# A change to a kernel

A Trainium2 kernel in Tile for eight cores. Each change is traced through the code before it is run; then its result is given, and at the end why.

## The inputs

From the reference program:

~~~python
kernel_name = 'mk_vit_tower_d1_tok_img768_r4_17024e'
~~~

The reference program's inputs, by name, type and shape, before any split over the cores:

~~~text
x: bfloat16 [16, 3, 96, 96]
L0_tok_ln_weight: bfloat16 [3840]
L0_tok_ln_bias: bfloat16 [3840]
L0_tok_proj_weight: bfloat16 [192, 3840]
L0_tok_proj_bias: bfloat16 [192]
L0_attn_w_qkv: bfloat16 [192, 2304]
L0_attn_scale: bfloat16 [12]
L0_attn_w_out: bfloat16 [768, 192]
L0_attn_b_out: bfloat16 [192]
L0_ffn_Ws: bfloat16 [192, 9]
L0_ffn_bs: bfloat16 [9]
L0_ffn_W1: bfloat16 [9, 192, 768]
L0_ffn_b1: bfloat16 [9, 768]
L0_ffn_W2: bfloat16 [9, 768, 192]
L0_ffn_b2: bfloat16 [9, 192]
~~~

## The kernel

This version passes the check below. Parts that the changes do not touch are left out, as marked.

~~~python
from concourse import bass, mybir
F32 = mybir.dt.float32
BF = mybir.dt.bfloat16
U32 = mybir.dt.uint32
AF = mybir.ActivationFunctionType
ALU = mybir.AluOpType
AX = mybir.AxisListType
CORES = ("core_a", "core_b", "hbm")
SHIFTS = ((0, 0), (0, -1), (0, 1), (-1, 0), (1, 0))
T = 72
BIG = 1.0e30
def input_shard_spec():
    return {
        "x": (CORES, None, None, None),
        "L0_tok_proj_weight": (CORES, None),
        "L0_tok_proj_bias": (CORES,),
    }
def kernel(tc, ins, outs):
    nc = tc.nc
    pool = tc.sbuf_pool(name="sbuf", bufs=1)
    psum = tc.psum_pool(name="psum", bufs=2)
    hpool = tc.sbuf_pool(name="hp", bufs=9)
    with pool as sb, psum as pp, hpool as hp:
        with tc.manual_schedule():
            _body(tc, nc, ins, outs, sb, pp, hp)
def _body(tc, nc, ins, outs, sb, pp, hp):
    out = outs[0]
    def bank(tag, shape, dt, name):
        return pp.tile(shape, dt, name=name, tag=tag, bufs={"h": 3, "y": 2, "m": 2, "d": 1}[tag])
    onesp = sb.tile([1, 168], BF, name="onesp")
    nc.gpsimd.memset(onesp[:], 0.0)
    nc.gpsimd.memset(onesp[:, 37:109].rearrange("p (a b) -> p a b", b=18)[:, :, 1:17], 1.0)
    ones = sb.tile([1, 128], BF, name="ones")
    nc.gpsimd.memset(ones[:], 1.0)
    wz = sb.tile([128, 512], BF, name="wz")
    nc.vector.memset(wz[:].bitcast(F32), 0.0)
    idle = [bank("d", [128, 512], F32, "psw")]
    def warm(n):
        for _ in range(n):
            nc.tensor.matmul(idle[0][:], lhsT=wz[:, 0:128], rhs=wz[:], start=True, stop=True)
# ... lines 41 to 47 stand in the diff
    scb = sb.tile([128, 12], BF, name="scb")
    def bc24(v):
# ... lines 50 to 83 stand in the diff
                            fill=0.0, base=0, channel_multiplier=1)
    perm = sb.tile([72, 72], BF, name="perm")
# ... lines 86 to 94 stand in the diff
    nc.gpsimd.memset(xb1[:].bitcast(F32), 0.0)
    stb = sb.tile([96, 3], BF, name="stb")
    e01 = sb.tile([108, 3], BF, name="e01")
    nc.gpsimd.memset(stb[:], 0.0)
    nc.gpsimd.memset(e01[:], 0.0)
    nc.gpsimd.memset(e01[:, 0:2], 1.0)
    e10 = sb.tile([1, 3], BF, name="e10")
    nc.gpsimd.memset(e10[:], 0.0)
    nc.gpsimd.memset(e10[:, 2:3], 1.0)
    every2 = sb.tile([128, 8, 24], BF, name="every2")
    nc.gpsimd.memset(every2[:].rearrange("p r d -> p (r d)").bitcast(F32), 0.0)
    epst = sb.tile([T, 1], F32, name="epst")
    nc.gpsimd.memset(epst[:], 1e-5)
    nc.scalar.preload_act_table_set("natural_log_exp_and_others")
    for i in range(2):
        nc.scalar.copy(qb[:, i].rearrange("p b c d -> p (b c d)"), wz[:])
    def at(dy, dx):
        o = 1 + (1 - dy) * 18 - dx
        return slice(o, o + 128)
    cnt = sb.tile([108, 1], BF, name="cnt")
    psc = bank("m", [128, 512], F32, "psc")
    for s, (dy, dx) in enumerate(SHIFTS):
        nc.tensor.matmul(psc[:, 0:1], lhsT=onesp[:, at(dy, dx)], rhs=ones[:, 0:1],
                         start=(s == 0), stop=(s == 4))
    warm(7)
    nc.vector.tensor_copy(cnt[:], psc[0:108, 0:1])
    inner = wl[:, 37:109, :].rearrange("p (a b) c -> p a b c", b=18)[:, :, 1:17, :].rearrange("p a b c -> p a (b c)")
# ... lines 122 to 156 stand in the diff
    for g in range(2):
# ... lines 158 to 200 stand in the diff
    wsb = sb.tile([65, 9], BF, name="wsb")
    b2 = sb.tile([128, 192], BF, name="b2")
    oht = sb.tile([128, 2, T], BF, name="oht")
# ... lines 204 to 210 stand in the diff
    nc.sync.dma_start(out=obias[:], in_=ins["L0_attn_b_out"][:].unsqueeze(0))
    w1a = [sb.tile([128, 3, 768], BF, name=f"w1a{i}") for i in range(3)]
    w1b = [sb.tile([65, 3, 768], BF, name=f"w1b{i}") for i in range(3)]
    w2 = [sb.tile([128, 3, 3, 384], BF, name=f"w2{i}") for i in range(3)]
    for i in range(3):
        es = slice(3 * i, 3 * i + 3)
        nc.sync.dma_start(out=w1a[i][:], in_=ins["L0_ffn_W1"][es, 0:128, :].rearrange("e k f -> k e f"))
        nc.sync.dma_start(out=w1b[i][0:64], in_=ins["L0_ffn_W1"][es, 128:192, :].rearrange("e k f -> k e f"))
        nc.sync.dma_start(out=w1b[i][64:65], in_=ins["L0_ffn_b1"][es, :].unsqueeze(0))
        if i == 0:
            nc.sync.dma_start(out=wsa[:], in_=ins["L0_ffn_Ws"][0:128, :])
            nc.sync.dma_start(out=wsb[0:64, :], in_=ins["L0_ffn_Ws"][128:192, :])
            nc.sync.dma_start(out=wsb[64:65, :], in_=ins["L0_ffn_bs"][:].unsqueeze(0))
            nc.sync.dma_start(out=b2[0:9, :], in_=ins["L0_ffn_b2"][:, :])
    for i in range(3):
        for k in range(3):
            nc.sync.dma_start(out=w2[i][:, k], in_=ins["L0_ffn_W2"][3 * i + k, :, :].rearrange(
                "(a p s) d -> p a (s d)", a=3, s=2))
    dga = sb.tile([108, 4, 36], BF, name="dga")
    dgm = sb.tile([108, 36], BF, name="dgm")
    rep = sb.tile([108, 108], BF, name="rep")
    nc.gpsimd.memset(dga[:], 0.0)
    nc.gpsimd.memset(dgm[:], 0.0)
    nc.gpsimd.memset(rep[:], 0.0)
    for g in range(3):
        nc.gpsimd.affine_select(out=dga[:], in_=dga[:], pattern=[[0, 4], [-1, 36]], compare_op=ALU.not_equal,
# ... lines 237 to 243 stand in the diff
    eio = sb.tile([128, 8, T], BF, name="eio")
    nc.gpsimd.iota(eio[:], pattern=[[1, 8], [0, T]], base=1, channel_multiplier=0, allow_small_or_imprecise_dtypes=True)
    pio = sb.tile([128, 1], F32, name="pio")
    nc.gpsimd.iota(pio[:], pattern=[[0, 1]], base=0, channel_multiplier=1, allow_small_or_imprecise_dtypes=True)
    nc.gpsimd.memset(pio[0:1, :], -1.0)
    nc.gpsimd.tensor_tensor(out=i2[:], in0=ident[:, 0:64], in1=ident[:, 64:128], op=ALU.add)
    nc.gpsimd.memset(oht[:].rearrange("p a t -> p (a t)").bitcast(F32), 0.0)
# ... lines 251 to 291 stand in the diff
    nc.vector.scalar_tensor_tensor(out=h1[:], in0=psa[0:T, 0:192], scalar=r0[:], in1=s2[:], op0=ALU.mult, op1=ALU.add)
    def layernorm_t(h, name, xl_out):
        bs = sb.tile([T, 6], F32, name=name + "bs")
        mv = sb.tile([T, 2], F32, name=name + "mv")
        nc.vector.bn_stats(bs[:], h[:])
        nc.vector.bn_aggr(mv[:], bs[:])
        r = rstd_of(mv[:, 1:2], name + "r")
        if name == "ln2":
            nc.scalar.preload_act_table_set("gelu_and_others")
        xl = sb.tile([T, 192], BF, name=name + "xl")
        nc.vector.tensor_scalar(out=xl[:], in0=h[:], scalar1=mv[:, 0:1], scalar2=r[:], op0=ALU.subtract, op1=ALU.mult)
        if name == "ln2":
            for i, t in enumerate((h2h, h2l)):
                for po, cols in ((poa, slice(0, 128)), (pob, slice(128, 192))):
                    for u in range(2):
                        nc.tensor.matmul(po[:, u, :], lhsT=pair(ident[0:T, 0:T], u), rhs=t[:, cols],
                                         start=(i == 0 and u == 0), stop=False)
        pt0 = bank("m", [128, 128], BF, name + "pt0")
        pt1 = bank("m", [128, 128], BF, name + "pt1")
        nc.tensor.transpose(pt0[:, 0:T], xl[:, 0:128], ident[0:T, 0:T])
        nc.tensor.transpose(pt1[0:64, 0:T], xl[:, 128:192], ident[0:T, 0:T])
        return pt0, pt1
    warm(8)
    pt0, pt1 = layernorm_t(h1, "ln1", None)
    def pitch(t):
        return t.rearrange("p (b n) -> p b n", b=2)[:, :, 0:36]
    nc.vector.tensor_copy(pitch(xa1[:]), pt0[:, 0:T].rearrange("p (b n) -> p b n", b=2))
    nc.scalar.copy(pitch(xb1[0:64, :]), pt1[0:64, 0:T].rearrange("p (b n) -> p b n", b=2))
    psq = [bank("h", [128, 2, 2, T], F32, f"psq{i}") for i in range(2)]
    psq2 = bank("h", [128, 2, T], F32, "psq2k"), bank("m", [128, 2, T], F32, "psq2q")
# ... lines 322 to 328 stand in the diff
                                     rhs=pitch(xx[:]), start=(k == 0 and n == 0 and (part == 0 or i == 2)),
                                     stop=(k == 1 and n == 1 and (part == 1 or i == 2)))
    vt = sb.tile([100, 768], BF, name="vt")
    psv = [bank("d", [128, 512], F32, "psv0")]
    def values(hf):
        cols = slice(1536 + 384 * hf, 1536 + 384 * hf + 384)
        nc.tensor.matmul(psv[hf][0:100, 0:384], lhsT=xa1[:, 0:100], rhs=wqa[:, cols], start=True, stop=False)
        nc.tensor.matmul(psv[hf][0:100, 0:384], lhsT=xb1[:, 0:100], rhs=wqb[:, cols], start=False, stop=True)
    def ev_v(hf):
        nc.scalar.copy(vt[:, 384 * hf:384 * hf + 384], psv[hf][0:100, 0:384])
    values(0)
    psd = [bank("y", [128, 4, 36], F32, f"psd{b}") for b in range(2)]
    for b in range(2):
        nc.tensor.matmul(psd[b][:], lhsT=ident[0:108, :], rhs=dga[:], start=True, stop=False)
    kt = sb.tile([128, 6, T], BF, name="kt")
    def ev_q(i, e, eng):
        p = slice(64 * e, 64 * e + 64)
        if i < 2:
            eng(qa[p, 2 * i:2 * i + 2, :, 36 * e:36 * e + 36],
                psq[i][p, 1].rearrange("p m (b t) -> p m b t", b=2))
        else:
# ... lines 350 to 367 stand in the diff
    def dots_a(o, m, b, **kw):
        nc.tensor.matmul(o, lhsT=qa[:, m, b, :],
                         rhs=kt[:, m, 36 * b:36 * b + 36], **kw)
    def dots_b(o, m, b, **kw):
        nc.tensor.matmul(o, lhsT=qb[:, m // 2, m % 2, b, :], rhs=kt[:, 4 + m // 2, 36 * b:36 * b + 36],
                         **kw)
    for m in range(4):
        dots_a(psd[0][:, m, :], m, 0, start=False, stop=False)
    for m in range(4):
        dots_b(psd[0][:, m, :], m, 0, start=False, stop=(m == 3))
    for b in range(2):
        for m in range(4):
            dots_b(psp[:, b, :], m, b, start=False, stop=False)
        for m in range(4):
            dots_a(psp[:, b, :], m, b, start=False, stop=(b == 1 and m == 3))
    for m in range(4):
        dots_a(psd[1][:, m, :], m, 1, start=False, stop=False)
    for m in range(4):
        dots_b(psd[1][:, m, :], m, 1, start=False, stop=(m == 3))
    spb = sb.tile([108, 2, 36], BF, name="spb")
    seM = sb.tile([108, 2, 36], F32, name="seM")
    nc.scalar.mul(spb[:], psp[0:108], 1.0 / 12.0)
    pse = bank("m", [108, 2, 36], F32, "pse")
    nc.tensor.matmul(pse[:], lhsT=ident[0:108, 0:108], rhs=dgm[:].unsqueeze(1).to_broadcast([108, 2, 36]),
                     start=True, stop=False)
    nc.tensor.matmul(pse[:], lhsT=rep[:], rhs=spb[:], start=False, stop=True)
    nc.scalar.copy(seM[:], pse[:])
    psv.append(bank("h", [128, 512], F32, "psv1"))
    values(1)
    idle[0] = bank("d", [128, 512], F32, "psw2")
    m8 = sb.tile([108, 2, 4, 8], F32, name="m8")
    nd2 = sb.tile([108, 2, 4, 36], F32, name="nd2")
    z = sb.tile([108, 2, 4, 36], F32, name="z")
    mx = sb.tile([108, 2, 4], F32, name="mx")
    ex = sb.tile([108, 2, 4, 36], BF, name="ex")
    sm = sb.tile([108, 2, 4], F32, name="sm")
    rs = sb.tile([108, 2, 4], F32, name="rs")
    at = sb.tile([108, 2, 4, 36], BF, name="at")
    def top(b):
        for m in range(4):
            nc.vector.max(m8[:, b, m, :], psd[b][0:108, m, :])
    def drop(b):
        for m in range(4):
            nc.vector.match_replace(nd2[:, b, m, :], m8[:, b, m, :], psd[b][0:108, m, :], BIG)
    def shift(b, m):
        nc.vector.tensor_tensor_reduce(z[:, b, m, :], nd2[:, b, m, :], seM[:, b, :], 1.0, 1.0e37,
                                       ALU.add, ALU.min, accum_out=mx[:, b, m:m + 1])
    z2 = sb.tile([108, 4, 36], F32, name="z2")
    def exps(lo):
        m = slice(lo, lo + 2)
        nc.vector.tensor_tensor(out=z2[:, m], in0=z[:, 1, m], in1=mx[:, 1, m].unsqueeze(2).to_broadcast([108, 2, 36]),
                                op=ALU.subtract)
        nc.scalar.activation(ex[:, 1, m], z2[:, m], AF.Exp, scale=-1.0)
    def sums(lo):
        nc.vector.tensor_reduce(sm[:, 1, lo:lo + 2], ex[:, 1, lo:lo + 2], axis=AX.X, op=ALU.add)
    def inv(b, m):
        nc.vector.reciprocal(rs[:, b, m], sm[:, b, m])
    def norm(b, m):
        n = m.stop - m.start
        nc.vector.tensor_tensor(out=at[:, b, m], in0=ex[:, b, m],
                                in1=rs[:, b, m].unsqueeze(2).to_broadcast([108, n, 36]), op=ALU.mult)
    top(0)
    drop(0)
    top(1)
    for m in range(4):
        shift(0, m)
        nc.scalar.activation(ex[:, 0, m, :], z[:, 0, m, :], AF.Exp, scale=-1.0, bias=mx[:, 0, m:m + 1],
                             accum_out=sm[:, 0, m:m + 1])
    drop(1)
    shift(1, 0)
    shift(1, 1)
    shift(1, 2)
    exps(0)
    shift(1, 3)
    exps(2)
    ev_v(1)
    inv(0, slice(0, 4))
    sums(0)
    norm(0, slice(0, 4))
    inv(1, slice(0, 2))
    sums(2)
    norm(1, slice(0, 2))
    inv(1, slice(2, 4))
    norm(1, slice(2, 4))
    warm(6)
    att = sb.tile([100, 4, 3, 36], BF, name="att")
    pstt = bank("h", [128, 4, 108], BF, "pstt0"), bank("y", [128, 2, 108], BF, "pstt1"), bank("y", [128, 2, 108], BF, "pstt2")
    avt = sb.tile([128, 6, T], BF, name="avt")
    pso = bank("m", [128, 512], F32, "pso")
    nc.tensor.matmul(pso[0:T, 0:192], lhsT=ones[:, 0:T], rhs=obias[:], start=True, stop=False)
    for m in range(4):
        nc.tensor.transpose(pstt[0][0:36, m, :], at[:, 0, m, :], ident[0:108, 0:108])
    for n in range(2):
        A(att[0:36, 2 * n:2 * n + 2].rearrange("p m g t -> p m (g t)"), pstt[0][0:36, 2 * n:2 * n + 2])
    for m in range(4):
        nc.tensor.transpose(pstt[1 + m // 2][64:100, m % 2, :], at[:, 1, m, :], ident[0:108, 0:108])
        if m % 2:
            V(att[64:100, m - 1:m + 1].rearrange("p m g t -> p m (g t)"), pstt[1 + m // 2][64:100])
    psav = [[bank(t, [128, 3, 36], F32, f"psav{n}{b}") for b, t in enumerate(("h", "hy"[n]))] for n in range(2)]
    for n, js in enumerate(((0, 1, 4), (2, 3, 5))):
        for b in range(2):
            p = slice(64 * b, 64 * b + 36)
            for k, j in enumerate(js):
# ... lines 471 to 475 left out
            (A, V)[b](avt[:, 3 * n:3 * n + 3, 36 * b:36 * b + 36], psav[n][b][:])
    for k, j in enumerate((0, 1, 4, 2, 3, 5)):
        nc.tensor.matmul(pso[0:T, 0:192], lhsT=avt[:, k, :], rhs=wo[:, j, :], start=False, stop=(k == 5))
    h2 = sb.tile([T, 192], F32, name="h2")
    nc.vector.tensor_tensor(out=h2[:], in0=h1[:], in1=pso[0:T, 0:192], op=ALU.add)
# ... lines 481 to 486 left out
    poa = bank("y", [36, 2, 128], F32, "poa")
    pob = bank("y", [36, 2, 64], F32, "pob")
    warm(5)
# ... lines 490 to 494 left out
    psr = bank("m", [128, 512], F32, "psr")
    hts = {}
    def up(e):
        i, k = divmod(e, 3)
        psh = bank("h", [128, 6, T], F32, "psh")
        for w, xx in ((w1a[i], xa2), (w1b[i], xb2)):
# ... lines 501 to 503 left out
            for c in range(6):
                a, s = divmod(c, 2)
                nc.tensor.matmul(psh[:, c, :], lhsT=w[:, k, slice(256 * a + s, 256 * a + 256, 2)], rhs=xx[:],
# ... lines 507 to 527 left out
    psl = bank("m", [128, T], F32, "psl")
    nc.tensor.matmul(psl[:], lhsT=lif[:].to_broadcast([T, 128]), rhs=ident[0:T, 0:T], start=True, stop=True)
    nc.vector.tensor_copy(lrow[:], psl[:])
    gb = sb.tile([128, 8, T], BF, name="gb")
    nc.vector.tensor_tensor(out=gb[:], in0=lrow[:].unsqueeze(1).to_broadcast([128, 8, T]), in1=eio[:], op=ALU.is_equal)
    hgs = {0: hts[0]}
    def mask(e):
        hgs[e] = hp.tile([128, 6, T], BF, name="hg")
        nc.vector.tensor_tensor(out=hgs[e][:], in0=hts[e][:],
                                in1=gb[:, e - 1, :].unsqueeze(1).to_broadcast([128, 6, T]), op=ALU.mult)
# ... lines 538 to 546 left out
    nc.vector.tensor_scalar(out=om[:], in0=th[:], scalar1=-1.0, scalar2=1.0, op0=ALU.mult, op1=ALU.add)
# ... lines 548 to 552 left out
    nc.vector.tensor_reduce(rsum[:], le[:], axis=AX.X, op=ALU.add)
    nc.vector.tensor_scalar(out=oht[:, 1, :], in0=lrow[:], scalar1=pio[:], scalar2=None, op0=ALU.is_equal)
    nc.vector.tensor_scalar(out=lsum[:], in0=rsum[:], scalar1=2.0, scalar2=-9.0, op0=ALU.mult, op1=ALU.add)
# ... lines 556 to 560 left out
    nc.vector.tensor_scalar(out=qr[:], in0=lif[:], scalar1=0.0, scalar2=pr[:], op0=ALU.not_equal, op1=ALU.mult)
# ... lines 562 to 572 left out
    psya = [bank(t, [128, T], F32, f"psya{n}") for n, t in enumerate("dm")]
# ... lines 574 to 580 left out
    psq = bank("h", [128, T], F32, "psqr")
    for t in (qrh, qrl):
        nc.tensor.matmul(psq[:], lhsT=t[:].to_broadcast([T, 128]), rhs=ident[0:T, 0:T], start=t is qrh, stop=t is qrl)
    pgb = sb.tile([128, 2, T], F32, name="pgb")
    nc.vector.tensor_scalar(out=pgb[:, 0], in0=psq[:], scalar1=-1.0, scalar2=1.0, op0=ALU.mult, op1=ALU.add)
    nc.vector.tensor_copy(pgb[:, 1], psq[:])
    psyb = [bank("h", [128, T], F32, f"psyb{n}") for n in range(2)]
# ... lines 588 to 597 left out
    for k, ps in ((0, psya), (1, psyb)):
        for n in range(2):
            ys[k, n] = sb.tile([128, T], BF, name=f"ys{k}{n}")
            nc.vector.tensor_tensor(out=ys[k, n][:], in0=ps[n][:], in1=pgb[:, n, :], op=ALU.mult)
    for k, po, idn in ((0, poa, ident), (1, pob, i2)):
# ... lines 603 to 605 left out
    nc.scalar.copy(res[:, :, 0:128], poa[:])
    nc.scalar.copy(res[:, :, 128:192], pob[:])
# ... lines 608 to 610 left out
    with tc.collective(replica_groups=[list(range(8))], shared_outs=[fin[:]], sems=2) as cc:
        parts = (slice(0, 22), slice(22, 36))
        for p, sem in zip(parts, cc.sems):
            cc.remote_dma_broadcast_einops(fin[p], resf[p], remote_sem=sem, repeat="R p f -> S p R f")
        for p, sem in zip(parts, cc.sems):
            cc.wait_inc(sem, 16, acquire=[fin[p]])
    for p in parts:
        nc.sync.dma_start(out=ov[p], in_=fin[p])
~~~

## The check

Each version is built for the chip and then run in the instruction-level simulator with its race detector on. The run must end, and the outputs must be finite and agree with the reference within bounds. A version can fail by a data race, a semaphore race, a deadlock, NaN or inf, wrong values, a read of memory that it has not written, or a refusal by the build. The simulator fills memory that was never written with NaN and refuses most reads of bytes that still belong to an earlier tile. Tile gives a tile its slot at its first write; tiles of one tag take their slots in the order in which the code first writes them, while other ready work may be reordered; a deadlock over slots is found when the kernel is built.

## Change 1, to the kernel above

~~~diff
--- before.py
+++ after.py
@@ -41,7 +41,7 @@
     wn = sb.tile([96, 960], BF, name="wn")
     lw = sb.tile([96, 960], BF, name="lw")
     lb = sb.tile([96, 960], BF, name="lb")
-    xa = sb.tile([72, 10, 98], BF, name="xa")
+    xa = sb.tile([72, 8, 98], BF, name="xa")
     wqkv = ins["L0_attn_w_qkv"]
     wqa = sb.tile([128, 2304], BF, name="wqa")
     wqb = sb.tile([128, 2304], BF, name="wqb")
@@ -50,34 +50,25 @@
         return v[:].rearrange("(g j) -> g j", g=4).unsqueeze(0).to_broadcast([24, 4, 960])
     nc.gpsimd.memset(xa[:, :, 0:1], 0.0)
     nc.gpsimd.memset(xa[:, :, 97:98], 0.0)
-    nc.gpsimd.memset(xa[:, 0, :], 0.0)
-    nc.gpsimd.memset(xa[:, 9, :], 0.0)
     xg = ins["x"][:, :, :, :].rearrange("b c y x -> (b c y) x").rearrange("(p u) x -> p u x", u=8)
     nc.sync.dma_start(out=wn[:], in_=ins["L0_tok_proj_weight"][:, :].rearrange("d (g j) -> (d g) j", g=4))
     nc.sync.dma_start(out=lw[:], in_=bc24(ins["L0_tok_ln_weight"]))
+    nc.sync.dma_start(out=xa[:, :, 1:97], in_=xg)
     nc.sync.dma_start(out=lb[:], in_=bc24(ins["L0_tok_ln_bias"]))
-    nc.sync.dma_start(out=xa[:, 1:9, 1:97], in_=xg)
-    nc.sync.dma_start(out=xa[1:72, 0, 1:97], in_=xg[0:71, 7, :])
-    nc.sync.dma_start(out=xa[0:71, 9, 1:97], in_=xg[1:72, 0, :])
+    nc.sync.dma_start(out=wqa[:, 0:768], in_=wqkv[0:128, 0:768])
+    nc.sync.dma_start(out=wqa[:, 768:1536], in_=wqkv[0:128, 768:1536])
+    nc.sync.dma_start(out=wqb[0:64, 0:1536], in_=wqkv[128:192, 0:1536])
     nc.sync.dma_start(out=scb[:], in_=ins["L0_attn_scale"][:].unsqueeze(0).to_broadcast([128, 12]))
     pbias = sb.tile([1, 24], BF, name="pbias")
     nc.sync.dma_start(out=pbias[:], in_=ins["L0_tok_proj_bias"][:].unsqueeze(0))
-    nc.sync.dma_start(out=wqa[:, 0:1536], in_=wqkv[0:128, 0:1536])
     wlf = sb.tile([96, 2520], BF, name="wl")
     nc.vector.memset(wlf[:].bitcast(F32), 0.0)
     wl = wlf[:].rearrange("p (a b) -> p a b", b=15)
     qa = sb.tile([128, 4, 2, 128], BF, name="qa")
     qb = sb.tile([128, 2, 2, 2, 128], BF, name="qb")
     nc.vector.memset(qa[:].rearrange("p a b c -> p (a b c)").bitcast(F32), 0.0)
-    mine = sb.tile([108, 288], BF, name="mine")
+    mine = [sb.tile([108, 96], BF, name=f"mine{c}") for c in range(3)]
     mine2 = sb.tile([3, 24], BF, name="mstat")
-    edge = sb.tile([72, 2, 6], F32, name="edge")
-    nc.gpsimd.memset(edge[:], 1.0)
-    for i, base in enumerate((0, -11)):
-        nc.gpsimd.affine_select(out=edge[:, i, :], in_=edge[:, i, :], pattern=[[-12, 6]], compare_op=ALU.not_equal,
-                                fill=0.0, base=base, channel_multiplier=1)
-    emask = sb.tile([72, 2], F32, name="emask")
-    nc.vector.tensor_reduce(emask[:], edge[:], axis=AX.X, op=ALU.min)
     ident = sb.tile([128, 128], BF, name="ident")
     nc.gpsimd.memset(ident[:], 1.0)
     nc.gpsimd.affine_select(out=ident[:], in_=ident[:], pattern=[[-1, 128]], compare_op=ALU.is_equal,
@@ -86,9 +77,18 @@
     for q in range(2):
         nc.gpsimd.tensor_copy(perm[:, 36 * q:36 * q + 36].rearrange("p (c b h) -> p c b h", c=3, b=2),
                               ident[0:72, 0:72].rearrange("p (b c h q) -> p q c b h", b=2, c=3, q=2)[:, q])
-    selg = sb.tile([96, 24], BF, name="selg")
+    sh = sb.tile([72, 2, 72], BF, name="sh")
+    nc.vector.tensor_copy(sh[:, 0, 1:72], ident[0:72, 0:71])
+    nc.vector.tensor_copy(sh[:, 1, 0:71], ident[0:72, 1:72])
+    for i, col in ((0, 0), (1, 11)):
+        nc.vector.memset(sh[:, i, :].rearrange("p (a b) -> p a b", b=12)[:, :, col:col + 1], 0.0)
+    msb = sb.tile([T, 128], BF, name="msb")
+    nc.vector.memset(msb[:].bitcast(F32), 0.0)
+    halves = sb.tile([128, 2], BF, name="halves")
     with nc.allow_low_precision("0/1 values"):
-        nc.vector.tensor_reduce(selg[:], ident[0:96, 0:96].rearrange("p (d g) -> p d g", g=4), axis=AX.X, op=ALU.add)
+        nc.vector.tensor_reduce(halves[:], ident[:].rearrange("p (e d) -> p e d", e=2), axis=AX.X, op=ALU.add)
+    sel2 = sb.tile([128, T], BF, name="sel2")
+    nc.vector.tensor_copy(sel2[:], ident[:, 2:3].to_broadcast([128, T]))
     xa1 = sb.tile([128, 128], BF, name="xa1")
     xb1 = sb.tile([128, 128], BF, name="xb1")
     nc.gpsimd.memset(xa1[:].bitcast(F32), 0.0)
@@ -122,35 +122,34 @@
     nc.vector.tensor_tensor(out=inner,
                             in0=wn[:].rearrange("p (a b) -> p a b", a=4),
                             in1=lw[:].rearrange("p (a b) -> p a b", a=4), op=ALU.mult)
-    psg = [bank("h", [128, 512], F32, f"psg{i}") for i in range(2)]
+    psg = [bank("h", [128, 96], F32, f"psg{c}") for c in range(3)]
     def fold(c):
-        o = psg[0][:, c * 96:(c + 1) * 96] if c < 2 else psg[1][:, 0:96]
         for s, (dy, dx) in enumerate(SHIFTS):
-            nc.tensor.matmul(o, lhsT=wl[:, at(dy, dx), 3 * s + c], rhs=ident[0:96, 0:96],
+            nc.tensor.matmul(psg[c][:], lhsT=wl[:, at(dy, dx), 3 * s + c], rhs=ident[0:96, 0:96],
                              start=(s == 0), stop=(s == 4))
-    for c in range(3):
-        fold(c)
-    st = sb.tile([96, 1], F32, name="st")
-    junk = sb.tile([96, 960], BF, name="junk")
-    junk2 = sb.tile([96, 960], BF, name="junk2")
-    nc.vector.tensor_tensor(out=junk2[:], in0=wn[:], in1=lb[:], op=ALU.mult)
-    nc.scalar.activation(junk[:], junk2[:], AF.Identity, accum_out=st[:])
-    nc.scalar.copy(stb[:, 2:3], st[:])
-    xv = xa[:]
+    def ev_fold(c, eng):
+        eng(mine[c][:].rearrange("p (g d) -> p g d", g=4), psg[c][0:108, :].rearrange("p (d g) -> p g d", g=4))
+    hx = bank("m", [128, 2, 98], F32, "hx")
+    for i, row in ((0, 7), (1, 0)):
+        nc.tensor.matmul(hx[0:72, i, :], lhsT=sh[:, i, :], rhs=xa[:, row, :], start=True, stop=True)
     xw = sb.tile([72, 6, 180], BF, name="xw")
     xw4 = xw[:].rearrange("p w (u v) -> p w u v", v=18)
-    def win(u, n):
-        return bass.AP(xv.tensor, xv.offset + 98 * u, [list(xv.ap[0]), [16, 6], [98, n], [1, 18]])
-    nc.vector.tensor_copy(xw4[:, :, 1:9, :], win(1, 8))
-    for i, u in ((0, 0), (1, 9)):
-        nc.vector.tensor_scalar(out=xw4[:, :, u, :],
-                                in0=bass.AP(xv.tensor, xv.offset + 98 * u, [list(xv.ap[0]), [16, 6], [1, 18]]),
-                                scalar1=emask[:, i:i + 1], scalar2=None, op0=ALU.mult)
-    nc.vector.tensor_copy(mine[:, 0:192].rearrange("p (c g d) -> p c g d", c=2, g=4),
-                          psg[0][0:108, 0:192].rearrange("p (c d g) -> p c g d", c=2, g=4))
-    nc.vector.tensor_copy(mine[:, 192:288].rearrange("p (g d) -> p g d", g=4),
-                   psg[1][0:108, 0:96].rearrange("p (d g) -> p g d", g=4))
-    every = sb.tile([108, 8, 288], BF, name="every")
+    def win(v, n):
+        return bass.AP(v.tensor, v.offset, [list(v.ap[0]), [16, 6], [98, n], [1, 18]])
+    nc.vector.tensor_copy(xw4[:, :, 1:9, :], win(xa[:], 8))
+    nc.vector.tensor_copy(xw4[:, :, 0:10:9, :], win(hx[0:72], 2))
+    fold(0)
+    ev_fold(0, nc.scalar.copy)
+    fold(1)
+    ev_fold(1, nc.scalar.copy)
+    st = sb.tile([96, 2], F32, name="st")
+    junk2 = sb.tile([96, 960], BF, name="junk2")
+    def bias_sum(k):
+        cols = slice(480 * k, 480 * k + 480)
+        nc.vector.tensor_tensor_reduce(junk2[:, cols], wn[:, cols], lb[:, cols], 1.0, 0.0, ALU.mult, ALU.add,
+                                       accum_out=st[:, k:k + 1])
+    bias_sum(0)
+    every = [sb.tile([108, 8, 96], BF, name=f"ev{c}") for c in range(3)]
     xt = sb.tile([108, 12, T], BF, name="xt")
     xq = sb.tile([108, 12, T], BF, name="xq")
     psx = [bank("y", [128, 432], F32, f"psx{g}") for g in range(2)]
@@ -158,43 +157,52 @@
         for w in range(6):
             o = psx[g][0:108, :].rearrange("p (k w) -> p k w", w=6)[:, :, w]
             nc.tensor.matmul(o, lhsT=xw[:, w, 72 * g:72 * g + 108], rhs=perm[:], start=(w == 0), stop=(w == 5))
-    pss = bank("m", [128, 512], F32, "pss")
-    for i in range(12):
-        nc.tensor.matmul(pss[0:3, 0:24], lhsT=e01[:], rhs=mine[:, 24 * i:24 * i + 24], start=(i == 0), stop=False)
-    nc.tensor.matmul(pss[0:3, 0:24], lhsT=stb[:], rhs=selg[:], start=False, stop=False)
-    nc.tensor.matmul(pss[0:3, 0:24], lhsT=e10[:], rhs=pbias[:], start=False, stop=True)
+    fold(2)
+    warm(1)
     xt5 = xt[:].rearrange("p (q g c) t -> p q g (c t)", q=2, g=2)
     xq5 = xq[:].rearrange("p (q g c) t -> p q g (c t)", q=2, g=2)
+    nc.vector.tensor_copy(xt5[:, :, 0], psx[0][0:108, :].rearrange("p (q k) -> p q k", q=2))
+    bias_sum(1)
     nc.scalar.copy(xt5[:, :, 1], psx[1][0:108, :].rearrange("p (q k) -> p q k", q=2))
+    ev_fold(2, nc.scalar.copy)
+    nc.vector.tensor_tensor(out=xq5[:, :, 0], in0=xt5[:, :, 0], in1=xt5[:, :, 0], op=ALU.mult)
     nc.scalar.activation(xq5[:, :, 1], psx[1][0:108, :].rearrange("p (q k) -> p q k", q=2), AF.Square)
-    nc.scalar.copy(mine2[:], pss[0:3, 0:24])
-    nc.scalar.copy(wqb[0:1, 0:1], mine2[0:1, 0:1])
-    nc.vector.tensor_copy(xt5[:, :, 0], psx[0][0:108, :].rearrange("p (q k) -> p q k", q=2))
-    nc.vector.tensor_tensor(out=xq5[:, :, 0], in0=xt5[:, :, 0], in1=xt5[:, :, 0], op=ALU.mult)
-    sel2 = sb.tile([128, T], BF, name="sel2")
-    nc.vector.tensor_copy(sel2[:], ident[:, 2:3].to_broadcast([128, T]))
-    msb = sb.tile([T, 128], BF, name="msb")
-    nc.vector.memset(msb[:].bitcast(F32), 0.0)
-    halves = sb.tile([128, 2], BF, name="halves")
-    with nc.allow_low_precision("0/1 values"):
-        nc.vector.tensor_reduce(halves[:], ident[:].rearrange("p (e d) -> p e d", e=2), axis=AX.X, op=ALU.add)
-    pst = bank("m", [128, 512], F32, "pst")
-    for i in range(12):
-        nc.tensor.matmul(pst[0:T, 0:1], lhsT=xt[:, i, :], rhs=cnt[:], start=(i == 0), stop=(i == 11))
-    warm(2)
-    with tc.collective(replica_groups=[list(range(8))], shared_outs=[every[:], every2[0:3]], sems=2) as cc:
-        recv, recv2 = cc.sems
-        cc.remote_dma_broadcast_einops(every[:], mine[:], remote_sem=recv, repeat="R p f -> S p R f")
-        cc.remote_dma_broadcast_einops(every2[0:3], mine2[:], remote_sem=recv2, repeat="R p f -> S p R f")
-        cc.wait_inc(recv, 16, acquire=[every[:]])
-        cc.wait_inc(recv2, 16, acquire=[every2[0:3]])
-    nsc = sb.tile([128, 12], BF, name="nsc")
-    nc.vector.tensor_scalar(out=nsc[:], in0=scb[:], scalar1=-1.0, scalar2=None, op0=ALU.mult)
-    wsq = [sb.tile([128, 768], BF, name=f"wsq{i}") for i in range(2)]
-    def scale_q(i, eng):
-        eng.tensor_tensor(out=wsq[i][:].rearrange("p (h d) -> p h d", d=64),
-                                in0=(wqa, wqb)[i][:, 0:768].rearrange("p (h d) -> p h d", d=64),
-                                in1=nsc[:].unsqueeze(2).to_broadcast([128, 12, 64]), op=ALU.mult)
+    with nc.allow_low_precision("two halves of a sum"):
+        nc.scalar.activation(stb[:, 2:3], st[:, 0:1], AF.Identity, bias=st[:, 1:2])
+    nc.vector.tensor_copy(wqa[0:1, 1536:1537], mine[2][0:1, 0:1])
+    pst = [bank("y", [128, 512], F32, f"pst{k}") for k in range(2)]
+    psa = bank("h", [128, 512], F32, "psa")
+    def totals(k, src, g2):
+        for n, (q, c) in enumerate((q, c) for q in range(2) for c in range(3)):
+            nc.tensor.matmul(pst[k][0:T, 0:1], lhsT=src[:, 6 * q + 3 * g2 + c, :], rhs=cnt[:],
+                             start=(g2 == 0 and n == 0), stop=(g2 == 1 and n == 5))
+    def project(c, g2):
+        for g in (g2, 2 + g2):
+            nc.tensor.matmul(psa[0:T, 0:192], lhsT=xt[:, 3 * g + c, :], rhs=every[c][:, :, 24 * g:24 * g + 24],
+                             start=(c == 0 and g == 0), stop=False)
+    outs_in = [(every[c][:], mine[c][:]) for c in range(3)] + [(every2[0:3], mine2[:])]
+    pss = bank("m", [128, 512], F32, "pss")
+    with tc.collective(replica_groups=[list(range(8))], shared_outs=[o for o, _ in outs_in], sems=4) as cc:
+        def send(k):
+            cc.remote_dma_broadcast_einops(outs_in[k][0], outs_in[k][1], remote_sem=cc.sems[k], repeat="R p f -> S p R f")
+        for k in range(3):
+            send(k)
+        totals(0, xt, 0)
+        totals(0, xt, 1)
+        for c in range(3):
+            nc.tensor.matmul(pss[0:3, 0:96], lhsT=e01[:], rhs=mine[c][:], start=(c == 0), stop=False)
+        nc.tensor.matmul(pss[0:3, 0:24], lhsT=e10[:], rhs=pbias[:], start=False, stop=False)
+        nc.tensor.matmul(pss[0:3, 0:96], lhsT=stb[:],
+                         rhs=ident[0:96, 0:96].rearrange("p (d g) -> p g d", g=4), start=False, stop=True)
+        with nc.allow_low_precision("sums of four, kept in fp32 until then"):
+            nc.vector.tensor_reduce(mine2[:], pss[0:3, 0:96].rearrange("p (g d) -> p d g", g=4), axis=AX.X, op=ALU.add)
+        send(3)
+        for (o, _), sem in zip(outs_in, cc.sems):
+            cc.wait_inc(sem, 16, acquire=[o])
+    project(0, 0)
+    project(0, 1)
+    totals(1, xq, 0)
+    totals(1, xq, 1)
     obias = sb.tile([1, 192], BF, name="obias")
     wo = sb.tile([128, 6, 192], BF, name="wo")
     wsa = sb.tile([128, 9], BF, name="wsa")
@@ -204,7 +212,6 @@
     i2 = sb.tile([128, 64], BF, name="i2")
     nc.gpsimd.memset(wqb[64:128, :].bitcast(F32), 0.0)
     nc.gpsimd.memset(b2[:].bitcast(F32), 0.0)
-    nc.sync.dma_start(out=wqb[0:64, 0:1536], in_=wqkv[128:192, 0:1536])
     nc.sync.dma_start(out=wqa[:, 1536:2304], in_=wqkv[0:128, 1536:2304])
     nc.sync.dma_start(out=wqb[0:64, 1536:2304], in_=wqkv[128:192, 1536:2304])
     nc.sync.dma_start(out=wo[:], in_=ins["L0_attn_w_out"][:, :].rearrange("(j p) d -> p j d", p=128))
@@ -237,7 +244,6 @@
                                 fill=-BIG, base=-36 * g, channel_multiplier=1)
         nc.gpsimd.affine_select(out=dgm[:], in_=dgm[:], pattern=[[-1, 36]], compare_op=ALU.not_equal,
                                 fill=4.0 * BIG, base=-36 * g, channel_multiplier=1)
-    scale_q(1, nc.gpsimd)
     for g in range(-2, 3):
         nc.gpsimd.affine_select(out=rep[:], in_=rep[:], pattern=[[-1, 108]], compare_op=ALU.not_equal,
                                 fill=1.0, base=36 * g, channel_multiplier=1)
@@ -251,41 +257,39 @@
     nc.gpsimd.memset(oht[0:1, 0, :], 1.0)
     ones65 = sb.tile([65, T], BF, name="ones65")
     nc.gpsimd.memset(ones65[64:65, :], 1.0)
-    for i in range(12):
-        nc.tensor.matmul(pst[0:T, 1:2], lhsT=xq[:, i, :], rhs=cnt[:], start=(i == 0), stop=(i == 11))
-    warm(1)
-    ms = sb.tile([T, 2], F32, name="ms")
-    nc.vector.tensor_scalar(out=ms[:], in0=pst[0:T, 0:2], scalar1=1.0 / 3840.0, scalar2=None, op0=ALU.mult)
+    ms = [sb.tile([T, 1], F32, name=f"ms{k}") for k in range(2)]
     mhl = sb.tile([128, T], BF, name="mhl")
     nv = sb.tile([T, 1], F32, name="nv")
-    nc.vector.tensor_scalar(out=msb[:, 0:1], in0=ms[:, 0:1], scalar1=-1.0, scalar2=None, op0=ALU.mult)
-    nc.vector.scalar_tensor_tensor(out=nv[:], in0=ms[:, 0:1], scalar=ms[:, 0:1], in1=ms[:, 1:2],
+    nsm = sb.tile([128, 6, 2], F32, name="nsm")
+    ksc = sb.tile([128, 2], F32, name="ksc")
+    def mean(k):
+        nc.vector.tensor_scalar(out=ms[k][:], in0=pst[k][0:T, 0:1], scalar1=1.0 / 3840.0, scalar2=None, op0=ALU.mult)
+    mean(0)
+    nc.vector.scalar_tensor_tensor(out=nsm[:], in0=scb[:].rearrange("p (j e) -> p j e", e=2), scalar=-1.0,
+                                   in1=halves[:].unsqueeze(1).to_broadcast([128, 6, 2]), op0=ALU.mult, op1=ALU.mult)
+    nc.vector.tensor_scalar(out=msb[:, 0:1], in0=ms[0][:], scalar1=-1.0, scalar2=None, op0=ALU.mult)
+    nc.vector.tensor_reduce(ksc[:], nsm[:, 2:4, :], axis=AX.X, op=ALU.add)
+    nc.vector.scalar_tensor_tensor(out=msb[:, 1:2], in0=ms[0][:], scalar=-1.0, in1=msb[:, 0:1],
                                    op0=ALU.mult, op1=ALU.subtract)
-    nc.vector.scalar_tensor_tensor(out=msb[:, 1:2], in0=ms[:, 0:1], scalar=-1.0, in1=msb[:, 0:1],
+    mean(1)
+    nc.vector.scalar_tensor_tensor(out=nv[:], in0=ms[0][:], scalar=ms[0][:], in1=ms[1][:],
                                    op0=ALU.mult, op1=ALU.subtract)
-    scale_q(0, nc.vector)
     def rstd_of(var, name, sign=1.0):
         ln = sb.tile([T, 1], F32, name=name + "l")
         r = sb.tile([T, 1], F32, name=name)
         nc.scalar.activation(ln[:], var, AF.Ln, bias=epst[:], scale=sign)
         nc.scalar.activation(r[:], ln[:], AF.Exp, scale=-0.5)
         return r
-    psa = bank("h", [128, 512], F32, "psa")
     pss2 = bank("m", [128, 512], F32, "pss2")
     psm = bank("m", [128, 128], BF, "psm")
     s2 = sb.tile([T, 192], F32, name="s2")
-    for c in range(3):
-        if c == 1:
-            nc.tensor.matmul(pss2[0:T, 0:192], lhsT=sel2[:], rhs=every2[:], start=True, stop=True)
-        if c == 2:
-            nc.tensor.transpose(psm[:, 0:T], msb[:], ident[0:T, 0:T])
-        for g in range(4):
-            i = c * 4 + g
-            nc.tensor.matmul(psa[0:T, 0:192], lhsT=xt[:, 3 * g + c, :],
-                             rhs=every[:, :, c * 96 + g * 24:c * 96 + g * 24 + 24],
-                             start=(i == 0), stop=False)
+    nc.tensor.transpose(psm[:, 0:T], msb[:], ident[0:T, 0:T])
+    nc.scalar.copy(mhl[:], psm[:, 0:T])
+    for c in (1, 2):
+        for g2 in range(2):
+            project(c, g2)
+    nc.tensor.matmul(pss2[0:T, 0:192], lhsT=sel2[:], rhs=every2[:], start=True, stop=True)
     r0 = rstd_of(nv[:], "r0", -1.0)
-    nc.scalar.copy(mhl[:], psm[:, 0:T])
     nc.scalar.copy(s2[:], pss2[0:T, 0:192])
     nc.tensor.matmul(psa[0:T, 0:192], lhsT=mhl[:], rhs=every2[:], start=False, stop=True)
     h1 = sb.tile([T, 192], F32, name="h1")
@@ -322,7 +326,7 @@
     for i in range(3):
         for k, xx in enumerate((xa1, xb1)):
             for part in range(2):
-                wt = (wqa, wqb)[k] if part == 0 else wsq[k]
+                wt = (wqa, wqb)[k]
                 for n in range(2):
                     c0 = 768 * (1 - part) + 128 * (2 * i + n)
                     nc.tensor.matmul((psq[i][:, part] if i < 2 else psq2[part][:])[:, n], lhsT=wt[:, c0:c0 + 128],
@@ -350,18 +354,19 @@
             eng(qb[p, :, e, :, 72:108], psq2[1][p].rearrange("p i (b t) -> p i b t", b=2))
     V, A = nc.vector.tensor_copy, nc.scalar.copy
     V(kt[:, 0:2], psq[0][:, 0])
-    A(kt[:, 2:4], psq[1][:, 0])
+    for n in range(2):
+        nc.scalar.mul(kt[:, 2 + n], psq[1][:, 0, n], ksc[:, n:n + 1])
     nc.vector.tensor_tensor(
-        out=qa[:, 0:2, :, 0:72].rearrange("p m b (e t) -> p (m b) e t", e=2),
-        in0=psq[0][:, 1].rearrange("p m (b t) -> p (m b) t", b=2).unsqueeze(2).to_broadcast([128, 4, 2, 36]),
-        in1=halves[:].unsqueeze(1).unsqueeze(3).to_broadcast([128, 4, 2, 36]), op=ALU.mult)
+        out=qa[:, 0:2, :, 0:72].rearrange("p m b (e t) -> p m b e t", e=2),
+        in0=psq[0][:, 1].rearrange("p m (b t) -> p m b t", b=2).unsqueeze(3).to_broadcast([128, 2, 2, 2, 36]),
+        in1=nsm[:, 0:2].unsqueeze(2).unsqueeze(4).to_broadcast([128, 2, 2, 2, 36]), op=ALU.mult)
     for e in range(2):
         ev_q(1, e, A)
     A(kt[:, 4:6], psq2[0][:])
     nc.vector.tensor_tensor(
         out=qb[:, :, :, :, 72:108],
         in0=psq2[1][:].rearrange("p i (b t) -> p i b t", b=2).unsqueeze(2).to_broadcast([128, 2, 2, 2, 36]),
-        in1=halves[:].unsqueeze(1).unsqueeze(3).unsqueeze(4).to_broadcast([128, 2, 2, 2, 36]), op=ALU.mult)
+        in1=nsm[:, 4:6].unsqueeze(3).unsqueeze(4).to_broadcast([128, 2, 2, 2, 36]), op=ALU.mult)
     ev_v(0)
     psp = bank("m", [128, 2, 36], F32, "psp")
     nc.tensor.matmul(psp[:], lhsT=wz[:, 0:128], rhs=wz[:, 0:72], start=True, stop=False)
~~~

### Trace

1. The hunks in order:
- `xa` goes from 10 rows to 8.
- DMAs are re-ordered: `wqa` in two pieces, and `wqb[0:64, 0:1536]` earlier.
- `mine` becomes three [108, 96] tiles; `edge`, `emask` and `selg` go.
- `sh` is new; `msb`, `halves` and `sel2` are made earlier.
- `psg` becomes three "h" banks and `hx` takes an "m" bank; `xw` is filled by two copies; `bias_sum` fills `st`.
- `every` becomes three tiles, `pst` two "y" banks, `psa` opens earlier, and the collective has four sems with compute inside.
- `scale_q`/`wsq` go. `nsm` and `ksc` arrive, `ms` is split, `psm` is written before `pss2`.
- The query weights are now unscaled; the scale enters at the `kt`, `qa` and `qb` evacuations.

2. Halo rows. Is column 0 of `sh[:, 0]` ever written? The copy fills columns 1 to 71. The memset through `b=12`, `col=0` fills 0, 12, ..., 60, so column 0 is written and image starts are zeroed. For `sh[:, 1]` the copy fills 0 to 70 and the memset fills 11, 23, ..., 71. Output m of slot 0 is row 7 of partition m-1; slot 1 gives row 0 of partition m+1. The columns of `xa` at 0 and 97 are memset and 1:97 come by DMA, so no NaN enters a product. This closes.

3. `hx` holds two `start=True` matmuls in one bank, 784 bytes. The second clears the written-bits of the bank, but by the Trainium skill's PSUM page it leaves the data; neither result is accumulated further, so both are readable. `win(hx[0:72], 2)` reaches 98 + 80 + 17 = 195, the last element of 196. `xw4[:, :, 0:10:9, :]` is rows 0 and 9, and rows 1 to 8 come from `xa`; all ten are written.

4. "h" slots (3): `psg0`, `psg1`, `psg2`, then `psa` in the slot freed by `ev_fold(0)`, then `psq0`, `psq1`, and `psq2k` after `h1` reads `psa`. "m" slots (2): `psc`, `hx`, `pss` after `cnt`, `psm` after the `hx` copy, `pss2` after `mine2`. "y": `psx0`, `psx1`, `pst0`, `pst1`, `psd0`, `psd1`. Can these cycle? TensorE runs `totals(0)`, the `pss` matmuls, `project(0, ·)`, `totals(1)`. `send(3)` needs `mine2`, which needs only `pss`, issued before the first wait on a received tile. `mean(1)` needs `totals(1)`, which does not need VectorE's later work. No cycle is seen.

5. Does `pss` still give the same sums? Each `mine[c]` is (g d), and the three matmuls accumulate over [0:3, 0:96]. `pbias` lands once, in g=0. `stb` goes through `ident` viewed as g d, sending row (d g) to column (g d). The reduction over g yields 24 columns. `bias_sum` fills `st[:, 0]` and `st[:, 1]`, and the activation adds them with an fp32 [96, 1] bias. The sums hold.

6. `project(c, g2)` uses g = g2 and 2+g2, with `xt` index 3g+c and `every[c]` columns 24g. The first call has c=0, g=0 and starts the group; the last project call is c=2 with g=1, 3; the `mhl` matmul stops it. `totals` visits 6q+3g2+c: 0, 1, 2, 6, 7, 8, then 3, 4, 5, 9, 10, 11. All twelve appear once, with start at the first and stop at the last.

7. The collective's four broadcasts each have their own sem, destination and `wait_inc(sem, 16)`, so no increment of one can meet another's wait. The write `wqa[0:1, 1536:1537]` precedes the DMA of `wqa[:, 1536:2304]`, which is tracked on the same tile and overwrites the cell. `wqb[0:64]` and the memset of `wqb[64:128]` are disjoint.

8. Scale. Block 2i+n holds heads 2(2i+n)+e on half e. `nsm[p, j, e]` is -scale of head 2j+e on its own half and 0 elsewhere. `ksc` sums e for j = 2, 3 and multiplies `kt[:, 2+n]`, while `ev_q(1, e, A)` leaves that query unscaled, so the product is scaled once. Blocks 0, 1 and 4, 5 are scaled through `qa` and `qb`. Numerically this matches the old scaling.

9. Are the new operands legal? Take the `qb` multiply first. `nsm[:, 4:6]` is [2,2],[1,2],[0,2],[0,36] as (step, count); the first two fold to [1,4]. `psq2[1]` gives [72,2],[0,2],[36,2],[1,36], and the last two fold to [1,72], three dims. The output folds to [128,8],[1,36]. All fit three free dims.

10. Now the `qa` multiply, `to_broadcast([128, 2, 2, 2, 36])` over m, b, e, t. The output has steps 256, 128, 36, 1, which fold to [128,4],[1,72]. `in0` has 72, 36, 0, 1: m and b fold, leaving [36,4],[0,2],[1,36]. `in1`, `nsm[:, 0:2].unsqueeze(2).unsqueeze(4)`, has [2,2],[0,2],[1,2],[0,36]. Does any neighbour pair fold? m over b needs 2 = 0·2; b over e needs 0 = 1·2; e over t needs 1 = 0·36. None folds, so four free dims remain beside the partition.

11. Does a two-tensor instruction hold that? The Trainium skill's page on DVE scalar operands names the layout `s3s3d3_tt`, three 3-D patterns. The old form had `halves` as [0,4],[1,2],[0,36], with m and b merged, exactly three. The new per-m scale with a zero step for b between m and e breaks that merge. A fourth free dim has no field, so the instruction cannot be encoded as written.

12. Weighing. Data flow, slots, sems and numbers trace through. The `in1` of the `qa` multiply is one pattern dimension over what the tensor-tensor layout holds, and that would be met at the build, before any run. The remaining doubt is whether the builder splits such an operand itself, which the printed lines do not show. The forecast is a refusal by the build.

Verdict before the run: the build refuses it (chance of passing: 30 in 100).

### Result

The version passed the check.

## Why change 1 passed

A near version deadlocked:

~~~text
concourse.bass_interp.DeadlockException: Deadlock detected!
Tile every2_222 (needed by I-293, InstRemoteDMABroadcastHostgenTriggerAnt from kernel.py::183) is waiting for a slot of tag 'every2' (without tag= or offset=, a tile's tag is its name) of pool 'sbuf' (bufs=1); all of that tag's slots are held by every2_172.
If the tiles on a line above must be live at the same time, raise bufs= for their tag or give some of them another tag.
Core 0, ins I-294, InstRegisterAlu from kernel.py::183 deadlocked waiting for instruction I-293, InstRemoteDMABroadcastHostgenTriggerAnt from kernel.py::183 to start in instruction I-294
[cut]
~~~

From that version to this one (the hunks that bear on the fault; 4 others are left out):

~~~diff
--- before.py
+++ after.py
@@ -146,9 +143,12 @@
     fold(1)
     ev_fold(1, nc.scalar.copy)
-    st = sb.tile([96, 1], F32, name="st")
+    st = sb.tile([96, 2], F32, name="st")
     junk2 = sb.tile([96, 960], BF, name="junk2")
-    nc.vector.tensor_tensor_reduce(junk2[:], wn[:], lb[:], 1.0, 0.0, ALU.mult, ALU.add, accum_out=st[:])
-    nc.scalar.copy(stb[:, 2:3], st[:])
-    every = [sb.tile([108, 8, 96], BF, name=f"every{c}") for c in range(3)]
+    def bias_sum(k):
+        cols = slice(480 * k, 480 * k + 480)
+        nc.vector.tensor_tensor_reduce(junk2[:, cols], wn[:, cols], lb[:, cols], 1.0, 0.0, ALU.mult, ALU.add,
+                                       accum_out=st[:, k:k + 1])
+    bias_sum(0)
+    every = [sb.tile([108, 8, 96], BF, name=f"ev{c}") for c in range(3)]
     xt = sb.tile([108, 12, T], BF, name="xt")
     xq = sb.tile([108, 12, T], BF, name="xq")
~~~

The easiest place to break was the name of the three receive tiles. The rule comes from the message: without tag= or offset=, "a tile's tag is its name", and pool `sbuf` has bufs=1.

The kernel already owns `every2 = sb.tile([128, 8, 24], BF, name="every2")`. The near version named the new tiles `name=f"every{c}"`, so its third tile, for c = 2, took that same tag. Its message says every2_222, needed by the broadcast I-293, waits for the slot held by every2_172. Likely every2_172 is the older [128, 8, 24] tile, which the printed `memset` writes early, and every2_222 is `every[2]`.

The holder could not let go first. It is itself a destination of the same collective, and `rhs=every2[:]` reads it later in the `pss2` and `mhl` matmuls.

The passing line is `every = [sb.tile([108, 8, 96], BF, name=f"ev{c}") for c in range(3)]`. Tags ev0, ev1 and ev2 collide with no printed name, so each tile has its own slot. The other edits shown here (`st` with two columns, `bias_sum` in two halves) do not touch that tag.

The four-free-dimension `in1` of the `qa` multiply was accepted by the build and gave right values in the simulator. Its run on a chip is not run.

The trace in hindsight. Step 11 went wrong: "A fourth free dim has no field, so the instruction cannot be encoded as written." Step 10's count of four unfolded dimensions for `nsm[:, 0:2].unsqueeze(2).unsqueeze(4)` stands. The limit was assumed. The Trainium skill's DVE page mentions `s3s3d3_tt` as a layout of three 3-D patterns that has no immediate, and the SBUF page speaks of a 4-D tensor layout. Step 12 then let that inference outweigh everything that had closed.

No step visited the SBUF tile names. Step 4 counted only the PSUM tags "h", "m" and "y", and step 6 used `every[c]` without its name. Setting `name=f"ev{c}"` beside `name="every2"` would have shown the nearest risk and its closing line.

To carry over. When a change splits one tile into a list named by an f-string, expand every name and compare it with the existing names of that pool, because without tag= or offset= and with bufs=1 a repeated name is a shared slot. A layout mentioned for one instruction form is not a stated limit on all operands.
